# Final weighted sum of the two expert results shared over three engines, and finer waits on the broadcast smoothing factors

A Trainium2 kernel in raw Bass, reviewed for correctness before it was run.

## The reference

~~~python
import numpy as np
import jax
import jax.numpy as jnp
def _softmax(x, axis=-1):
    return jax.nn.softmax(x, axis=axis)
def _gelu(x):
    return jax.nn.gelu(x, approximate=True)
def _silu(x):
    return jax.nn.silu(x)
def _sigmoid(x):
    return jax.nn.sigmoid(x)
def _layernorm(x, axis=-1, eps=1e-05):
    m = jnp.mean(x, axis=axis, keepdims=True)
    v = jnp.var(x, axis=axis, keepdims=True)
    return (x - m) / jnp.sqrt(v + eps)
def _scatter_add(tgt, idx, src, axis=0):
    return tgt.at[idx].add(src)
def _segment_sum(src, seg, n):
    return jax.ops.segment_sum(src, seg, n)
kernel_name = 'mk_flamingo_gated_d1_seqx_r8_f01f62'
def setup_inputs(seed: int=0):
    np.random.seed(seed)
    _w = jnp.asarray
    def _rec_inputs():
        import jax
        import jax.numpy as jnp
        _rk = jax.random.key(seed)
        x = -0.000125 + 0.9999 * jax.random.normal(jax.random.fold_in(_rk, 1), (4, 256, 256), jnp.float32)
        _lenS = 256 - jax.random.randint(jax.random.fold_in(_rk, 7), (4,), 0, max(1, 256 // 4) + 1, jnp.int32)
        _lenS2 = 256 - jax.random.randint(jax.random.fold_in(_rk, 8), (4,), 0, max(1, 256 // 4) + 1, jnp.int32)
        fside_BxS2xS2_0 = -3.05549e-07 + 0.0199987 * jax.random.normal(jax.random.fold_in(_rk, 11), (4, 256, 256), jnp.float32)
        _ctx_1024P = jax.random.normal(jax.random.fold_in(_rk, 12), (4, 16, 128), jnp.float32)
        _ctx_1024c = jax.random.dirichlet(jax.random.fold_in(_rk, 512), 0.3 * jnp.ones((16,), jnp.float32), (4, 256))
        _ctx_1024t = jnp.einsum('bsk,bkd->bsd', _ctx_1024c, _ctx_1024P)
        _ctx_1024t = _ctx_1024t * jax.lax.rsqrt(jnp.mean(jnp.square(_ctx_1024t)) + 1e-12) * 0.953939
        ctx_1024 = 6.82029e-06 + 0.0200006 * (_ctx_1024t + 0.3 * jax.random.normal(jax.random.fold_in(_rk, 612), (4, 256, 128), jnp.float32))
        _g = jax.random.normal(jax.random.fold_in(_rk, 9001), (2, 1), jnp.float32)
        _g = jnp.sign(_g) * jnp.maximum(jnp.abs(_g), 1.0) + (_g == 0) * 1.0
        g_xattn = _g[0]
        g_ffn = _g[1]
        return (x, fside_BxS2xS2_0, ctx_1024, g_xattn, g_ffn)
    x, fside_BxS2xS2_0, ctx_1024, g_xattn, g_ffn = _rec_inputs()
    def _L0_xattn_setup():
        import jax, jax.numpy as jnp
        import numpy as np
        EPS = 1e-06
        QMAX = 127.0
        def _smooth_quant_linear(x, w):
            amax_x = jnp.max(jnp.abs(x), axis=0)
            amax_w = jnp.max(jnp.abs(w), axis=0)
            s = jnp.sqrt(jnp.maximum(amax_x, EPS) / jnp.maximum(amax_w, EPS))
            s = jnp.maximum(s, EPS)
            xs = x / s
            ws = w * s
            x_scale = jnp.maximum(jnp.max(jnp.abs(xs), axis=-1, keepdims=True), EPS) / QMAX
            w_scale = jnp.maximum(jnp.max(jnp.abs(ws), axis=-1, keepdims=True), EPS) / QMAX
            x_q = jnp.clip(jnp.round(xs / x_scale), -QMAX, QMAX)
            w_q = jnp.clip(jnp.round(ws / w_scale), -QMAX, QMAX)
            return x_q @ w_q.T * x_scale * w_scale.T
        def _expert_forward(xe, guw, dw):
            h = _smooth_quant_linear(xe, guw)
            gate, up = jnp.split(h, 2, axis=-1)
            a = jax.nn.silu(gate) * up
            return _smooth_quant_linear(a, dw)
        key = jax.random.key(seed)
        k1, k2, k3 = jax.random.split(key, 3)
        E, T, D, I = (8, 256, 256, 128)
        x = jax.random.normal(k1, (E, T, D), dtype=jnp.float32)
        gate_up_weight = jax.random.normal(k2, (E, 2 * I, D), dtype=jnp.float32) * 0.02
        down_weight = jax.random.normal(k3, (E, D, I), dtype=jnp.float32) * 0.02
        return {'x': x, 'gate_up_weight': gate_up_weight, 'down_weight': down_weight}
    _L0_xattn_all = _L0_xattn_setup()
    _L0_xattn_in = {k: v for k, v in _L0_xattn_all.items() if k in ()}
    del _L0_xattn_all
    def _L0_ffn_setup():
        import jax, jax.numpy as jnp
        import numpy as np
        B, S, H, I, E, K, R = (4, 128, 256, 896, 8, 2, 64)
        SCALING = 16.0 / 64.0
        key = jax.random.key(seed)
        ks = jax.random.split(key, 14)
        rn = lambda k, shape, sc: jax.random.normal(k, shape, jnp.float32) * sc
        x = rn(ks[0], (B, S, H), 1.0)
        expert_wealth = jnp.full((E,), 100.0, jnp.float32)
        conf_W = rn(ks[1], (E, H), 0.02)
        conf_b = ((jnp.arange(E) - E / 2.0) * 0.1).astype(jnp.float32)
        base_gate = rn(ks[2], (H, I), H ** (-0.5))
        base_up = rn(ks[3], (H, I), H ** (-0.5))
        base_down = rn(ks[4], (I, H), I ** (-0.5))
        gate_A = rn(ks[5], (E, H, R), H ** (-0.5))
        gate_B = rn(ks[6], (E, R, I), 0.01)
        up_A = rn(ks[7], (E, H, R), H ** (-0.5))
        up_B = rn(ks[8], (E, R, I), 0.01)
        down_A = rn(ks[9], (E, I, R), I ** (-0.5))
        down_B = rn(ks[10], (E, R, H), 0.01)
        return {'hidden_states': x, 'expert_wealth': expert_wealth, 'conf_W': conf_W, 'conf_b': conf_b, 'base_gate': base_gate, 'base_up': base_up, 'base_down': base_down, 'gate_A': gate_A, 'gate_B': gate_B, 'up_A': up_A, 'up_B': up_B, 'down_A': down_A, 'down_B': down_B}
    _L0_ffn_all = _L0_ffn_setup()
    _L0_ffn_in = {k: v for k, v in _L0_ffn_all.items() if k in ('expert_wealth', 'conf_W', 'conf_b', 'base_gate', 'base_up', 'base_down', 'gate_A', 'gate_B', 'up_A', 'up_B', 'down_A', 'down_B')}
    del _L0_ffn_all
    return {'x': x, 'fside_BxS2xS2_0': fside_BxS2xS2_0, 'ctx_1024': ctx_1024, 'g_xattn': g_xattn, 'g_ffn': g_ffn, 'L0_ffn_expert_wealth': _L0_ffn_in['expert_wealth'], 'L0_ffn_conf_W': _L0_ffn_in['conf_W'], 'L0_ffn_conf_b': _L0_ffn_in['conf_b'], 'L0_ffn_base_gate': _L0_ffn_in['base_gate'], 'L0_ffn_base_up': _L0_ffn_in['base_up'], 'L0_ffn_base_down': _L0_ffn_in['base_down'], 'L0_ffn_gate_A': _L0_ffn_in['gate_A'], 'L0_ffn_gate_B': _L0_ffn_in['gate_B'], 'L0_ffn_up_A': _L0_ffn_in['up_A'], 'L0_ffn_up_B': _L0_ffn_in['up_B'], 'L0_ffn_down_A': _L0_ffn_in['down_A'], 'L0_ffn_down_B': _L0_ffn_in['down_B']}
def reference(x, fside_BxS2xS2_0, ctx_1024, g_xattn, g_ffn, L0_ffn_expert_wealth, L0_ffn_conf_W, L0_ffn_conf_b, L0_ffn_base_gate, L0_ffn_base_up, L0_ffn_base_down, L0_ffn_gate_A, L0_ffn_gate_B, L0_ffn_up_A, L0_ffn_up_B, L0_ffn_down_A, L0_ffn_down_B):
    import jax
    import jax.numpy as jnp
    def _L0_xattn_ref(x, gate_up_weight, down_weight):
        import jax, jax.numpy as jnp
        import numpy as np
        EPS = 1e-06
        QMAX = 127.0
        def _smooth_quant_linear(x, w):
            amax_x = jnp.max(jnp.abs(x), axis=0)
            amax_w = jnp.max(jnp.abs(w), axis=0)
            s = jnp.sqrt(jnp.maximum(amax_x, EPS) / jnp.maximum(amax_w, EPS))
            s = jnp.maximum(s, EPS)
            xs = x / s
            ws = w * s
            x_scale = jnp.maximum(jnp.max(jnp.abs(xs), axis=-1, keepdims=True), EPS) / QMAX
            w_scale = jnp.maximum(jnp.max(jnp.abs(ws), axis=-1, keepdims=True), EPS) / QMAX
            x_q = jnp.clip(jnp.round(xs / x_scale), -QMAX, QMAX)
            w_q = jnp.clip(jnp.round(ws / w_scale), -QMAX, QMAX)
            return x_q @ w_q.T * x_scale * w_scale.T
        def _expert_forward(xe, guw, dw):
            h = _smooth_quant_linear(xe, guw)
            gate, up = jnp.split(h, 2, axis=-1)
            a = jax.nn.silu(gate) * up
            return _smooth_quant_linear(a, dw)
        return jax.vmap(_expert_forward)(x, gate_up_weight, down_weight)
    def _L0_ffn_ref(hidden_states, expert_wealth, conf_W, conf_b, base_gate, base_up, base_down, gate_A, gate_B, up_A, up_B, down_A, down_B):
        import jax, jax.numpy as jnp
        import numpy as np
        B, S, H, I, E, K, R = (4, 128, 256, 896, 8, 2, 64)
        SCALING = 16.0 / 64.0
        x = hidden_states
        conf = jax.nn.sigmoid(jnp.einsum('bsh,eh->bse', x, conf_W) + conf_b)
        bids = conf * expert_wealth
        top_bids, sel = jax.lax.top_k(bids, K)
        routing = jax.nn.softmax(top_bids, axis=-1)
        base_g = jnp.einsum('bsh,hi->bsi', x, base_gate)
        base_u = jnp.einsum('bsh,hi->bsi', x, base_up)
        out = jnp.zeros_like(x)
        for e in range(E):
            g = base_g + x @ gate_A[e] @ gate_B[e] * SCALING
            u = base_u + x @ up_A[e] @ up_B[e] * SCALING
            h = jax.nn.silu(g) * u
            oe = h @ base_down + h @ down_A[e] @ down_B[e] * SCALING
            we = jnp.sum(routing * (sel == e), axis=-1)
            out = out + we[..., None] * oe
        return out
    x = x + jnp.tanh(g_xattn[0]) * _L0_xattn_ref(_layernorm(x, axis=-1), fside_BxS2xS2_0, ctx_1024)
    x = x + jnp.tanh(g_ffn[0]) * _L0_ffn_ref(_layernorm(x, axis=-1), L0_ffn_expert_wealth, L0_ffn_conf_W, L0_ffn_conf_b, L0_ffn_base_gate, L0_ffn_base_up, L0_ffn_base_down, L0_ffn_gate_A, L0_ffn_gate_B, L0_ffn_up_A, L0_ffn_up_B, L0_ffn_down_A, L0_ffn_down_B)
    return x
_drawn_inputs = setup_inputs
def setup_inputs(seed=0):
    import zlib
    import numpy as np
    out = dict(_drawn_inputs(seed))
    spreads = {'L0_ffn_expert_wealth': (100.0, 0.6)}
    factors = {'fside_BxS2xS2_0': 5.904,
     'ctx_1024': 5.792,
     'L0_ffn_conf_W': 7.166,
     'L0_ffn_conf_b': 4.886,
     'L0_ffn_gate_A': 5.682,
     'L0_ffn_gate_B': 5.668,
     'L0_ffn_up_A': 5.858,
     'L0_ffn_up_B': 5.821,
     'L0_ffn_down_A': 5.927,
     'L0_ffn_down_B': 5.881}
    for name, (base, spread) in spreads.items():
        noise = np.random.default_rng([zlib.crc32(name.encode()), seed]).standard_normal(out[name].shape)
        drawn = base * np.exp(spread * noise) if base else spread * noise
        out[name] = jnp.asarray(drawn.astype(out[name].dtype))
    for name, factor in factors.items():
        out[name] = (out[name] * factor).astype(out[name].dtype)
    return out
~~~

## The kernel before

This version passed the check below.

Parts that the change does not touch are left out, as marked.

~~~python
from contextlib import ExitStack
import concourse.bass as bass
from concourse import mybir
ALU = mybir.AluOpType
ACT = mybir.ActivationFunctionType
F32 = mybir.dt.float32
F32R = mybir.dt.float32r
I32 = mybir.dt.int32
U32 = mybir.dt.uint32
BF16 = mybir.dt.bfloat16
AX_X = mybir.AxisListType.X
P = 128
EPS = 1e-6
LN_EPS = 1e-5
QMAX = 127.0
ROUND = 1.5 * 2.0 ** 23
BIG = 3.0e38
GE = 2
def pair_tiles(pairs, groups):
    return (pairs + groups * (P - 1)) // P
def products_of(m):
    def split_product(outs, hi, lo, whi, wlo, first, last):
# ... lines 23 to 31 left out
def build(nc, x, fside, ctxw, g_xattn, g_ffn, wealth, conf_W, conf_b,
          base_gate, base_up, base_down, gate_A, gate_B, up_A, up_B, down_A, down_B, xn, gun, yg, out):
    NB, S, H = x.shape
    I2 = ctxw.shape[2]
    E, _, R = gate_A.shape
    I = base_gate.shape[1]
    ER = E * R
    SCALING = 16.0 / 64.0
    TB = S // P
    NT = NB * TB
    HC, EC, IC = H // P, ER // P, I // P
    IH = I // 2
    K = 2
    NG = K * NT
    PAIRS = NG * P
    G = E // GE
    GR = GE * R
    PT = pair_tiles(PAIRS, G)
# ... lines 50 to 53 left out
    with stack:
        def sem(name):
            return stack.enter_context(nc.semaphore(name))
        def sb(name, shape, dt=F32, scope=stack):
            return scope.enter_context(nc.sbuf_tensor(name, shape, dt))
        def ps(name, shape, dt=F32, scope=stack):
            return scope.enter_context(nc.psum_tensor(name, shape, dt))
        xs_all = sb("x_resid", [P, NT, H])
        ident = sb("ident", [P, P])
        identb = sb("identb", [P, P], BF16)
# ... lines 64 to 71 left out
        RING, RW = 4, 512
# ... lines 73 to 76 left out
        mask = sb("mask", [P, PT, GE])
        share = sb("share", [P, K, NT])
        gates = sb("gates", [P, 2])
        base_scope = ExitStack()
# ... lines 81 to 191 left out
        with part3:
            yr = sb("yr", [P, K, NT, H], F32, part3)
        psum = ExitStack()
        with psum:
            A = [ps(f"bank{i}", [P, 512], F32, psum) for i in range(8)]
# ... lines 197 to 216 left out
        s_ratio, s_sq, s_srs = sem("s_ratio"), sem("s_sq"), sem("s_srs")
        s_diag, s_bc, s_smooth, s_am1, s_inv1 = sem("s_diag"), sem("s_bc"), sem("s_smooth"), sem("s_am1"), sem("s_inv1")
        s_scaled, s_clip, s_q1i, s_q1Tp, s_q1T = sem("s_scaled"), sem("s_clip"), sem("s_q1i"), sem("s_q1Tp"), sem("s_q1T")
        s_diagw, s_wbc, s_wrow, s_mm1, s_deq1 = sem("s_diagw"), sem("s_wbc"), sem("s_wrow"), sem("s_mm1"), sem("s_deq1")
        s_sg, s_a = sem("s_sg"), sem("s_a")
        s_ratio2, s_sq2, s_srs2 = sem("s_ratio2"), sem("s_sq2"), sem("s_srs2")
        s_diag2, s_bc2, s_smooth2, s_am2, s_inv2 = sem("s_diag2"), sem("s_bc2"), sem("s_smooth2"), sem("s_am2"), sem("s_inv2")
        s_scaled2, s_clip2, s_q2i, s_q2Tp, s_q2T = sem("s_scaled2"), sem("s_clip2"), sem("s_q2i"), sem("s_q2Tp"), sem("s_q2T")
        s_diagc, s_cbc, s_crow, s_mm2, s_deq2, s_x1 = sem("s_diagc"), sem("s_cbc"), sem("s_crow"), sem("s_mm2"), sem("s_deq2"), sem("s_x1")
        s_gate, s_sc2g = sem("s_gate"), sem("s_sc2g")
        s_bg, s_bu, s_bgc, s_buc = sem("s_bg"), sem("s_bu"), sem("s_bgc"), sem("s_buc")
        d_bn = [sem("d_bn0"), sem("d_bn1")]
        s_stat2, s_var2, s_std2, s_rstd2, s_x2 = sem("s_stat2"), sem("s_var2"), sem("s_std2"), sem("s_rstd2"), sem("s_x2")
        s_x2Tp, s_x2hi, s_x2lo, s_cWTp, s_cWT, s_confT, s_confTc, s_conf = sem("s_x2Tp"), sem("s_x2hi"), sem("s_x2lo"), sem("s_cWTp"), sem("s_cWT"), sem("s_confT"), sem("s_confTc"), sem("s_conf")
        s_logit, s_sig, s_bids, s_route, s_dif, s_share = sem("s_logit"), sem("s_sig"), sem("s_bids"), sem("s_route"), sem("s_dif"), sem("s_share")
        s_zero, s_warm, s_rounder = sem("s_zero"), sem("s_warm"), sem("s_rounder")
        s_before, s_onesb, s_iota = sem("s_before"), sem("s_onesb"), sem("s_iota")
        s_before0 = sem("s_before0")
        s_pickb, s_rank, s_atrow, s_attrib, s_sorted, s_plan = (sem("s_pickb"), sem("s_rank"), sem("s_atrow"), sem("s_attrib"),
                                                               sem("s_sorted"), sem("s_plan"))
        d_xin, d_y = sem("d_xin"), sem("d_y")
        d_bin = [sem("d_bin0"), sem("d_bin1")]
        s_gadd, s_uadd = sem("s_gadd"), sem("s_uadd")
        s_direct = sem("s_direct")
        s_xT, s_xhi, s_xlo = sem("s_xT"), sem("s_xhi"), sem("s_xlo")
        s_A, s_xac, s_xaT, s_xahi, s_xalo = sem("s_A"), sem("s_xac"), sem("s_xaT"), sem("s_xahi"), sem("s_xalo")
        s_g, s_u, s_silu, s_h = sem("s_g"), sem("s_u"), sem("s_silu"), sem("s_h")
        s_hT, s_hhi, s_hlo = sem("s_hT"), sem("s_hhi"), sem("s_hlo")
        s_Wd = sem("s_Wd")
        s_down, s_zc, s_zT, s_zhi, s_zlo, s_y, s_yc = (sem("s_downp"), sem("s_zc"), sem("s_zT"), sem("s_zhi"), sem("s_zlo"),
                                                       sem("s_y"), sem("s_yc"))
        d_rows = [sem(f"d_rows{b}") for b in range(NB)]
        s_out1, s_outr, d_out = sem("s_out1"), sem("s_outr"), sem("d_out")
        chunks = []
        def view(n):
            return raw[:, n % RING, :]
        def add(moves, hi, lo, width):
            chunks.append((moves, hi, lo, width))
        def add_rows(source, hi, lo):
            for i in range(2):
                cols = slice(i * IH, (i + 1) * IH)
                add([(view(len(chunks))[:, 0:IH], source[:, cols])], hi[:, cols], lo[:, cols], IH)
        for gu, w in enumerate((base_gate, base_up)):
            for c in range(HC):
                add_rows(w[c * P:(c + 1) * P, :], Wbase_hi[:, gu, c, :], Wbase_lo[:, gu, c, :])
        CH_BASE = len(chunks)
        for c in range(HC):
            for gu, w in enumerate((gate_A, up_A)):
                add([(view(len(chunks)).rearrange("p (e r) -> p e r", e=E), w[:, c * P:(c + 1) * P, :].rearrange("e h r -> h e r"))],
                    WA_hi[:, c, gu].rearrange("p g r -> p (g r)"), WA_lo[:, c, gu].rearrange("p g r -> p (g r)"), ER)
        CH_A = len(chunks)
        for gu, w in enumerate((gate_B, up_B)):
            for g in range(G):
                add_rows(w[GE * g:GE * (g + 1)].rearrange("e r i -> (e r) i"), WB_hi[:, gu, g, :], WB_lo[:, gu, g, :])
        CH_B = len(chunks)
        for c in range(IC):
            add([(view(len(chunks)).rearrange("p (e r) -> p e r", e=E), down_A[:, c * P:(c + 1) * P, :].rearrange("e i r -> i e r"))],
                WdA_hi[:, c].rearrange("p g r -> p (g r)"), WdA_lo[:, c].rearrange("p g r -> p (g r)"), ER)
        CH_DA = len(chunks)
        for g in range(0, G, 2):
            add([(view(len(chunks)).rearrange("p (g h) -> p g h", g=2), down_B[GE * g:GE * (g + 2)].rearrange("(g a) r h -> (a r) g h", a=GE))],
                WdB_hi[:, g:g + 2, :].rearrange("p g h -> p (g h)"), WdB_lo[:, g:g + 2, :].rearrange("p g h -> p (g h)"), 2 * H)
        CH_1 = len(chunks)
        for c0 in range(0, IC, 2):
            c1 = min(c0 + 2, IC)
            w = (c1 - c0) * H
            add([(view(len(chunks))[:, 0:w].rearrange("p (c h) -> p c h", h=H),
                  base_down[c0 * P:c1 * P, :].rearrange("(c p) h -> p c h", p=P))],
                Wd_hi[:, c0:c1, 0:H], Wd_lo[:, c0:c1, 0:H], w)
        NCH = len(chunks)
        landed = []
        for n in range(NCH):
            landed.append((landed[n - RING] if n >= RING else 0) + 16 * len(chunks[n][0]))
        PRE = NT - 2
        def results(b, k):
            g0 = (k * NT + TB * b) * P
            return yg[g0:g0 + TB * P, :].rearrange("(t p) h -> p t h", p=P)
        block = stack.enter_context(nc.Block())
        @block.sync
        def _(sp):
            xv = x.rearrange("b (j p) h -> p (b j) h", p=P)
            for b in range(NB):
                sp.dma_start(xs_all[:, 2 * b:2 * b + 2, :], xv[:, 2 * b:2 * b + 2, :]).then_inc(d_x[b], 16)
            for n, (moves, _, _, _) in enumerate(chunks):
                if n >= RING:
                    sp.wait_ge(s_wlo, n - RING + 1)
                for dst, src in moves:
                    sp.dma_start(dst, src).then_inc(d_raw[n % RING], 16)
            sp.wait_ge(d_y, 16 * PT)
            for b in range(NB):
                for k in range(K):
                    sp.dma_start(yr[:, k, TB * b:TB * (b + 1), :], results(b, k)).then_inc(d_rows[b], 16)
            ov = out.rearrange("b (j p) h -> b p j h", p=P)
            for b in range(NB):
                sp.wait_ge(s_outr, TB * (b + 1))
                sp.dma_start(ov[b], xs_all[:, TB * b:TB * (b + 1), :]).then_inc(d_out, 16)
            sp.wait_ge(d_out, 16 * NB)
        @block.gpsimd
        def _(pool):
            g = nc.gpsimd
            g.memset(ident[:, :], 0.0).then_inc(s_zero, 1)
            g.memset(ones[:, :], 1.0).then_inc(s_ones, 1)
            pool.wait_ge(s_zero, 1)
            g.affine_select(out=ident[:, :], in_=ident[:, :], compare_op=ALU.not_equal, fill=1.0, base=0,
                            pattern=[[-1, P]], channel_multiplier=1).then_inc(s_ident, 1)
            pool.wait_ge(s_ident, 1)
            g.tensor_copy(identb[:, :], ident[:, :]).then_inc(s_identb, 1)
            g.memset(before[:, :], 1.0).then_inc(s_before0, 1)
            pool.wait_ge(s_before0, 1)
            g.affine_select(out=before[:, :], in_=before[:, :], compare_op=ALU.is_ge, fill=0.0, base=-1,
                            pattern=[[1, P]], channel_multiplier=-1).then_inc(s_before, 1)
            pool.wait_ge(s_before, 1)
            g.tensor_copy(beforeb[:, :], before[:, :]).then_inc(s_before, 1)
            g.memset(onesb[:, :], 1.0).then_inc(s_onesb, 1)
            for i, value in enumerate((ROUND, -ROUND)):
                g.memset(rounder[:, i:i + 1], value).then_inc(s_rounder, 1)
            for e in range(E):
                g.memset(down[:, e:e + 1], float(E - e)).then_inc(s_down1, 1)
            g.iota(icol[:, :], pattern=[[1, P]], base=0, channel_multiplier=0).then_inc(s_iota, 1)
            g.iota(irow[:, :], pattern=[[1, 1]], base=0, channel_multiplier=1).then_inc(s_iota, 1)
            g.iota(ipad[:, :], pattern=[[P, PT]], base=PAIRS, channel_multiplier=1).then_inc(s_iota, 1)
            def split_lo(n):
                _, hi, lo, width = chunks[n]
                src = raw[:, n % RING, 0:width]
                if n >= CH_1:
                    src = src.rearrange("p (c h) -> p c h", h=H)
                pool.wait_ge(s_whi, n + 1)
                g.tensor_tensor(lo, src, hi, ALU.subtract).then_inc(s_wlo, 1)
            lo_done = [0]
# ... lines 346 to 352 left out
            lo(4)
            pool.wait_ge(s_srs, 4)
            for b in range(NB):
                for w in range(2):
                    if b >= 1:
                        pool.wait_ge(s_bc, 2 * b - 1 + w)
                    g.tensor_tensor(diag[:, 2 * w:2 * w + 2, :], ident[:, :].unsqueeze(1).to_broadcast([P, HC, P]),
                                    s_rs[:, w, b, :].unsqueeze(2).to_broadcast([P, HC, P]), ALU.mult).then_inc(s_diag, 1)
            lo(4)
            for b in range(NB):
                pool.wait_ge(s_inv1, b + 1)
                if b == 0:
                    pool.wait_ge(s_bc, 2 * NB)
                else:
                    pool.wait_ge(s_wbc, b)
                g.tensor_tensor(*spread(2, sc1[:, b, 2:4])).then_inc(s_diagw, 1)
                lo(2)
            for b in range(NB):
                pool.wait_ge(s_sg, b + 1)
                g.tensor_tensor(q2[:, b, 0:2, :], hq[:, b % 2, :, 0:I2], hq[:, b % 2, :, I2:2 * I2], ALU.mult).then_inc(s_a, 1)
            pool.wait_ge(s_wbc, NB)
            pool.wait_ge(s_srs2, 1)
            for b in range(NB):
                if b >= 1:
                    pool.wait_ge(s_bc2, b)
                g.tensor_tensor(*spread(2, s_rs2[:, :, b])).then_inc(s_diag2, 1)
            lo(2)
            for b in range(NB):
                pool.wait_ge(s_inv2, b + 1)
                if b == 0:
                    pool.wait_ge(s_bc2, NB)
                else:
                    pool.wait_ge(s_cbc, b)
                g.tensor_tensor(*spread(2, sc2[:, b, 2:4])).then_inc(s_diagc, 1)
                lo(1)
            lo(CH_1 - lo_done[0])
            def gather(j):
                if j:
                    pool.wait_ge(s_xT, j)
                g.indirect_dma_start(out=xin[:, :], out_offset=None, in_=xn,
                                     in_offset=bass.IndirectOffsetOnAxis(ap=tok[:, j:j + 1], axis=0)).then_inc(d_xin, 16)
            def gather_base(j):
                if j >= 3:
                    pool.wait_ge(s_gadd, j - 1)
                    pool.wait_ge(s_uadd, j - 1)
                g.indirect_dma_start(out=bin_[:, j % 2].rearrange("p a i -> p (a i)"), out_offset=None, in_=gun,
                                     in_offset=bass.IndirectOffsetOnAxis(ap=tok[:, j:j + 1], axis=0)).then_inc(d_bin[j % 2], 16)
            def scatter(j):
                pool.wait_ge(s_yc, j + 1)
                g.indirect_dma_start(out=yg, out_offset=bass.IndirectOffsetOnAxis(ap=dest[:, j:j + 1], axis=0),
                                     in_=yb[:, :], in_offset=None).then_inc(d_y, 16)
            pool.wait_ge(s_plan, 1)
            pool.wait_ge(d_xn, 16 * NB)
            pool.wait_ge(s_share, 3)
            gather(0)
            gather(1)
            for i in range(2):
                pool.wait_ge(d_bn[i], 16 * NT // 2)
            pool.wait_ge(s_direct, 1)
            gather_base(1)
            gather_base(2)
            for n in range(CH_1, NCH):
                split_lo(n)
            for j in range(1, PT + 3):
                if 2 <= j < PT:
                    gather(j)
                if 3 <= j < PT:
                    gather_base(j)
                if j >= 3:
                    scatter(j - 3)
        @block.scalar
        def _(act):
            a = nc.scalar
            wv = fside.rearrange("b (j p) h -> p b j h", p=P)
            cv = ctxw.rearrange("b (j p) h -> p b j h", p=P)
            for b in range(NB):
                a.dma_start(q1[:, 2:4, b, :], wv[:, b]).then_inc(d_w[b], 16)
            for b in range(NB):
                a.dma_start(q2[:, b, 2:4, :], cv[:, b]).then_inc(d_c, 16)
            a.dma_start(cW[:, :], conf_W).then_inc(d_small, 16)
            a.dma_start(rows[:, 0, :], conf_b.rearrange("(a e) -> a e", a=1).to_broadcast([P, E])).then_inc(d_small, 16)
            a.dma_start(rows[:, 1, :], wealth.rearrange("(a e) -> a e", a=1).to_broadcast([P, E])).then_inc(d_small, 16)
            a.dma_start(gin[:, 0:1], g_xattn.rearrange("(a e) -> a e", a=1).to_broadcast([P, 1])).then_inc(d_small, 16)
            a.dma_start(gin[:, 1:2], g_ffn.rearrange("(a e) -> a e", a=1).to_broadcast([P, 1])).then_inc(d_small, 16)
            def split(count, end=CH_1):
                for _ in range(count):
                    if done[0] >= end:
                        break
                    n = done[0]
                    _, hi, _, width = chunks[n]
                    src = raw[:, n % RING, 0:width]
                    if n >= CH_1:
                        src = src.rearrange("p (c h) -> p c h", h=H)
                    act.wait_ge(d_raw[n % RING], landed[n])
                    a.copy(hi, src).then_inc(s_whi, 1)
                    done[0] += 1
            done = [0]
            act.wait_ge(s_var, 1)
            a.activation(rstd[:, :], mv[:, :, 1], ACT.Sqrt).then_inc(s_std, 1)
# ... lines 452 to 467 left out
            for step in range(NB + 2):
                if step < NB:
                    for i in range(4):
                        act.wait_ge(s_inv1, step + 1)
                        a.activation(q1[:, i, step, :], q1[:, i, step, :], ACT.Identity, scale=inv1[:, step, i:i + 1],
                                     bias=rounder[:, 0:1]).then_inc(s_scaled, 1)
                b = step - 1
# ... lines 475 to 489 left out
            for step in range(NB + 2):
                if step < NB:
                    for i in range(4):
                        act.wait_ge(s_inv2, step + 1)
                        a.activation(q2[:, step, i, :], q2[:, step, i, :], ACT.Identity, scale=inv2[:, step, i:i + 1],
                                     bias=rounder[:, 0:1]).then_inc(s_scaled2, 1)
                b = step - 1
# ... lines 497 to 518 left out
            def base_out(t):
                for gu, (made, copied, pp) in enumerate(((s_bg, s_bgc, pG), (s_bu, s_buc, pU))):
                    act.wait_ge(made, t + 1)
                    if t >= 2 and gu == 0:
# ... lines 523 to 540 left out
            act.wait_ge(s_dif, 1)
            a.activation(share[:, 0, :], dif[:, :], ACT.Sigmoid).then_inc(s_share, 1)
            a.activation(share[:, 1, :], dif[:, :], ACT.Sigmoid, scale=-1.0).then_inc(s_share, 1)
            for t in range(3, PRE):
                split(3)
# ... lines 546 to 594 left out
                    down_A_group(j - 1, 1, g)
                if not last:
                    x_hi(j + 1)
                silu(j)
                if not last:
                    xa_hi(j + 1)
            x_hi(0)
            base_out(PRE)
            xa_hi(0, first=True)
            for t in range(PRE + 1, NT):
                base_out(t)
            for i in range(2):
                act.wait_ge(d_bn[i], 16 * NT // 2)
            split(NCH - CH_1, NCH)
            tile(0, back=False, back2=False)
            tile(1, back2=False)
            tile(2, back3=False)
            with act.Fori(3, PT - 1) as j:
                tile(j)
            tile(PT - 1, last=True)
            g = group(PT - 1)
            h_hi(PT - 1)
            z_hi(PT - 2)
            down_A_group(PT - 1, 0, g)
            down_A_group(PT - 1, 1, g)
            z_hi(PT - 1)
        @block.vector
        def _(dve):
            v = nc.vector
            chains = [0]
            s_chain = sem("s_chain")
            def link(ins):
                ins.then_inc(s_chain, 1)
                chains[0] += 1
                dve.wait_ge(s_chain, chains[0])
            for t in range(NT):
                dve.wait_ge(d_x[t // TB], 16)
                v.bn_stats(bst[:, t, :], xs_all[:, t, :]).then_inc(s_stat, 1)
            for t in range(NT):
                dve.wait_ge(s_stat, t + 1)
                ins = v.bn_aggr(mv[:, t, :], bst[:, t, :])
            link(ins)
            v.tensor_scalar(mv[:, :, 1], mv[:, :, 1], LN_EPS, None, ALU.add).then_inc(s_var, 1)
            for b in range(NB):
                dve.wait_ge(s_wT, b + 1)
                v.tensor_reduce(amx[:, 1, b, :], A[4 + b][:, :].rearrange("p (c s) -> p c s", c=HC), AX_X, ALU.max,
                                apply_absolute_value=True).then_inc(s_wamax, 1)
            dve.wait_ge(s_std, 1)
            v.reciprocal(rstd[:, :], rstd[:, :]).then_inc(s_rstd, 1)
            dve.wait_ge(s_rstd, 1)
            for t in range(NT):
                v.tensor_scalar(q1[:, t % TB, t // TB, :], xs_all[:, t, :], mv[:, t, 0:1], rstd[:, t:t + 1],
                                ALU.subtract, ALU.mult).then_inc(s_xn, 1)
            for b in range(NB):
                dve.wait_ge(s_xT1, b + 1)
                v.tensor_reduce(amx[:, 0, b, :], A[b][:, :].rearrange("p (c s) -> p c s", c=HC), AX_X, ALU.max,
                                apply_absolute_value=True).then_inc(s_xamax, 1)
            dve.wait_ge(s_xamax, NB)
            dve.wait_ge(s_wamax, NB)
            v.tensor_scalar(amx[:, :, :, :], amx[:, :, :, :], EPS, None, ALU.max).then_inc(s_srs, 1)
            dve.wait_ge(s_srs, 1)
            v.reciprocal(tmp8[:, :, :], amx[:, 1]).then_inc(s_srs, 1)
            dve.wait_ge(s_srs, 2)
            v.tensor_tensor(tmp8[:, :, :], amx[:, 0], tmp8[:, :, :], ALU.mult).then_inc(s_ratio, 1)
            for b in range(NB):
                dve.wait_ge(s_cT, b // 2 + 1)
                v.tensor_reduce(amx2[:, 1, b:b + 1], A[6 + b // 2][:, (b % 2) * S:(b % 2 + 1) * S], AX_X, ALU.max,
                                apply_absolute_value=True).then_inc(s_camax, 1)
            dve.wait_ge(s_sq, 1)
            v.tensor_scalar(s_rs[:, 1], s_rs[:, 1], EPS, None, ALU.max).then_inc(s_srs, 1)
            dve.wait_ge(s_srs, 3)
            v.reciprocal(s_rs[:, 0], s_rs[:, 1]).then_inc(s_srs, 1)
            dve.wait_ge(s_srs, 4)
            def smooth(b):
                dve.wait_ge(s_bc, 2 * b + 2)
                dve.wait_ge(s_xn, NT)
                dve.wait_ge(d_w[b], 16)
                for w in range(2):
                    qv = q1[:, 2 * w:2 * w + 2, b, :]
                    v.tensor_tensor(qv, qv, A[b][:, w * H:(w + 1) * H].unsqueeze(1).to_broadcast([P, 2, H]), ALU.mult).then_inc(s_smooth, 1)
                dve.wait_ge(s_smooth, 2 * b + 2)
                v.tensor_reduce(am1[:, b, :], q1[:, :, b, :], AX_X, ALU.max, apply_absolute_value=True).then_inc(s_am1, 1)
                dve.wait_ge(s_am1, b + 1)
                scales(am1[:, b, :], inv1[:, b, :], sc1[:, b, :], s_inv1, b)
            def scales(am, inv, sc, s_inv, b):
                link(v.tensor_scalar(am, am, EPS, None, ALU.max))
                v.tensor_scalar(sc, am, 1.0 / QMAX, None, ALU.mult)
                link(v.reciprocal(inv, am))
                v.tensor_scalar(inv, inv, QMAX, None, ALU.mult).then_inc(s_inv, 1)
            def clip1(b):
                dve.wait_ge(s_scaled, 4 * b + 4)
                qf = q1[:, :, b, :]
                v.tensor_scalar(qf, qf, ROUND + QMAX, ROUND - QMAX, ALU.min, ALU.max).then_inc(s_clip, 1)
            def q1T_copy(b):
                dve.wait_ge(s_q1Tp, b + 1)
                if b >= 2:
                    dve.wait_ge(s_mm1, b - 1)
                v.tensor_copy(q1T[:, b % 2].rearrange("p a c s -> p (a c s)"), Ab[b % 2][:, :]).then_inc(s_q1T, 1)
            def deq1(b):
                dve.wait_ge(s_mm1, b + 1)
                dve.wait_ge(s_wrow, b + 1)
                if b >= 2:
                    dve.wait_ge(s_a, b - 1)
                for j in range(TB):
                    ins = v.scalar_tensor_tensor(out=hq[:, b % 2, j, :], in0=A[4 + b % 2][:, j * S:(j + 1) * S],
# ... lines 700 to 737 left out
            def x1_norm(b):
# ... lines 739 to 741 left out
                for t in range(TB * b, TB * (b + 1)):
                    v.tensor_scalar(q1[:, t % TB, t // TB, :], xs_all[:, t, :], mv2[:, t, 0:1], rstd2[:, t:t + 1],
                                    ALU.subtract, ALU.mult).then_inc(s_x2, 1)
            def x2_lo(b):
# ... lines 746 to 748 left out
            def x1_rows(b):
# ... lines 750 to 756 left out
                dve.wait_ge(s_deq2, b + 1)
                xv_ = xs_all[:, 2 * b:2 * b + 2, :]
                v.tensor_tensor(xv_, xv_, hq[:, b % 2], ALU.add).then_inc(s_x1, 1)
                dve.wait_ge(s_x1, b + 1)
                for t in range(TB * b, TB * (b + 1)):
                    ins = v.bn_stats(bst2[:, t, :], xs_all[:, t, :])
                link(ins)
                for t in range(TB * b, TB * (b + 1)):
                    ins = v.bn_aggr(mv2[:, t, :], bst2[:, t, :])
                link(ins)
                vs = mv2[:, TB * b:TB * (b + 1), 1]
                v.tensor_scalar(vs, vs, LN_EPS, None, ALU.add).then_inc(s_var2, 1)
            for step in range(NB + 5):
                if step < NB:
# ... lines 771 to 789 left out
            dve.wait_ge(d_small, 80)
            v.tensor_tensor(bids[:, :, :], A[4][:, 0:NT * E].rearrange("p (t e) -> p t e", t=NT), row(0), ALU.add).then_inc(s_logit, 1)
            dve.wait_ge(s_sig, 1)
            dve.wait_ge(s_down1, E)
            down_b = down[:, :].unsqueeze(1).to_broadcast([P, NT, E])
            link(v.tensor_tensor(bids[:, :, :], bids[:, :, :], row(1), ALU.mult))
            for k in range(K):
# ... lines 797 to 801 left out
                if k == 0:
                    link(v.scalar_tensor_tensor(out=bids[:, :, :], in0=pick[:, k], scalar=-BIG, in1=bids[:, :, :],
                                                op0=ALU.mult, op1=ALU.add))
                else:
                    v.tensor_tensor(dif[:, :], best[:, 0, :], best[:, 1, :], ALU.subtract).then_inc(s_dif, 1)
            pick_ = pick[:, :, :, :].rearrange("p k t (g a) -> p (k t) g a", a=GE)
            link(v.tensor_reduce(gp[:, :, :], pick_, AX_X, ALU.add))
            v.tensor_copy(pickb[:, :, :], gp[:, :, :]).then_inc(s_pickb, 1)
            v.tensor_reduce(par[:, :], pick_[:, :, :, 1], AX_X, ALU.add)
            dve.wait_ge(s_iota, 3)
            v.tensor_copy(fcol[:, :], icol[:, :])
# ... lines 813 to 816 left out
            CNT = NG * G
            def floor_of(out_, in_, plus):
                link(v.tensor_scalar(out_, in_, 1.0 / P, plus - 0.5 + 0.5 / P, ALU.mult, ALU.add))
                link(v.tensor_scalar(out_, out_, ROUND, ROUND, ALU.add, ALU.subtract))
            floor_of(tiles_g[:, :], A[7][:, CNT:CNT + G], 1.0 - 1.0 / P)
            link(v.tensor_copy(csum[:, 0, G:2 * G], tiles_g[:, :]))
            for i, d in enumerate((1, 2)):
                link(v.tensor_tensor(csum[:, i + 1, G:2 * G], csum[:, i, G:2 * G], csum[:, i, G - d:2 * G - d], ALU.add))
            ends = csum[:, 2, G:2 * G]
            link(v.tensor_tensor(start_g[:, :], ends, tiles_g[:, :], ALU.subtract))
            link(v.scalar_tensor_tensor(out=place[:, :, :], in0=start_g[:, :].unsqueeze(1).to_broadcast([P, NG, G]), scalar=float(P),
                                        in1=A[7][:, 0:CNT].rearrange("p (g e) -> p g e", g=NG), op0=ALU.mult, op1=ALU.add))
            link(v.tensor_tensor(place[:, :, :], place[:, :, :], gp[:, :, :], ALU.mult))
            link(v.tensor_reduce(placef[:, :], place[:, :, :], AX_X, ALU.add))
            floor_of(ptile[:, :], placef[:, :], 0.0)
            link(v.scalar_tensor_tensor(out=prow[:, :], in0=ptile[:, :], scalar=-float(P), in1=placef[:, :], op0=ALU.mult, op1=ALU.add))
            v.tensor_tensor(atrow[:, :, :], prow[:, :].unsqueeze(2).to_broadcast([P, NG, P]),
                            fcol[:, :].unsqueeze(1).to_broadcast([P, NG, P]), ALU.is_equal).then_inc(s_atrow, 1)
# ... lines 835 to 841 left out
            link(v.tensor_tensor(past[:, :, :], fcol[0:1, 0:PT].unsqueeze(2).to_broadcast([1, PT, G]),
                                 ends[0:1].unsqueeze(1).to_broadcast([1, PT, G]), ALU.is_ge))
            link(v.tensor_reduce(gidf[:, :], past[:, :, :], AX_X, ALU.add))
            link(v.tensor_scalar(gidf[:, :], gidf[:, :], float(G - 1), None, ALU.min))
            v.tensor_copy(gid[:, :], gidf[:, :])
            dve.wait_ge(s_sorted, 1)
            link(v.tensor_copy(sorted_[:, :, :], A[6][:, 0:4 * PT].rearrange("p (a j) -> p a j", a=4)))
            v.tensor_scalar(mask[:, :, 1], sorted_[:, 2, :], SCALING, None, ALU.mult)
            v.tensor_scalar(mask[:, :, 0], sorted_[:, 2, :], -SCALING, SCALING, ALU.mult, ALU.add)
            link(v.scalar_tensor_tensor(out=destf[:, :], in0=sorted_[:, 0, :], scalar=float(P), in1=sorted_[:, 1, :],
                                        op0=ALU.mult, op1=ALU.add))
            link(v.tensor_tensor(sorted_[:, 3, :], sorted_[:, 3, :], fpad[:, :], ALU.mult))
            link(v.tensor_tensor(destf[:, :], destf[:, :], fpad[:, :], ALU.add))
            link(v.tensor_tensor(destf[:, :], destf[:, :], sorted_[:, 3, :], ALU.subtract))
            link(v.tensor_copy(dest[:, :], destf[:, :]))
            v.tensor_scalar(tok[:, :], dest[:, :], NT * P - 1, None, ALU.bitwise_and).then_inc(s_plan, 1)
            dve.wait_ge(s_share, 2)
            v.tensor_scalar(share[:, :, :], share[:, :, :], gates[:, 1:2], None, ALU.mult).then_inc(s_share, 1)
            dve.wait_ge(s_plan, 1)
            dve.wait_ge(s_share, 3)
# ... lines 862 to 889 left out
            def g_add(j, slot, first=False):
# ... lines 891 to 895 left out
                dve.wait_ge(s_h, j)
                v.tensor_tensor(halves(gb[:, :]), pG[:, :, 0:IH], halves(bin_[:, slot, 0, :]), ALU.add).then_inc(s_gadd, 1)
            def u_add(j, slot, first=False):
                dve.wait_ge(s_u, j + 1)
# ... lines 900 to 902 left out
                dve.wait_ge(s_hT, j)
                v.tensor_tensor(halves(hbuf[:, :]), pU[:, :, 0:IH], halves(bin_[:, slot, 1, :]), ALU.add).then_inc(s_uadd, 1)
            def h_mul(j):
                dve.wait_ge(s_silu, j + 1)
# ... lines 907 to 933 left out
                if not last:
                    xa_mask(j + 1)
                    xa_lo(j + 1)
                if back:
                    z_mask(j - 1, not back2)
            x_lo(0)
            xa_mask(0, True)
            xa_lo(0)
            for i in range(2):
                dve.wait_ge(d_bn[i], 16 * NT // 2)
            tile(0, 0, back=False, back2=False)
            tile(1, 1, back2=False)
            tile(2, 0, back3=False)
            tile(3, 1)
            with dve.Fori(4, PT - 2, 2) as j:
                tile(j, 0)
                tile(j + 1, 1)
            tile(PT - 1, (PT - 1) % 2, last=True)
            z_lo(PT - 2)
            h_lo(PT - 1)
            y_copy(PT - 2)
            z_mask(PT - 1)
            z_lo(PT - 1)
            y_copy(PT - 1)
            for b in range(NB):
                dve.wait_ge(d_rows[b], 16 * K)
                for k, done in enumerate((s_out1, s_outr)):
                    for t in range(TB * b, TB * (b + 1)):
                        if k:
                            dve.wait_ge(s_out1, t + 1)
                        v.scalar_tensor_tensor(out=xs_all[:, t, :], in0=yr[:, k, t, :], scalar=share[:, k, t:t + 1],
                                               in1=xs_all[:, t, :], op0=ALU.mult, op1=ALU.add).then_inc(done, 1)
        @block.tensor
        def _(pe):
            m = nc.tensor
            pe.wait_ge(s_ident, 1)
            pe.wait_ge(s_identb, 1)
            pe.wait_ge(s_ones, 1)
            for b in range(NB):
                pe.wait_ge(d_w[b], 16)
                for c in range(HC):
                    for j in range(TB):
                        ins = m.transpose(A[4 + b][:, c * S + j * P:c * S + (j + 1) * P], q1[:, 2 + j, b, c * P:(c + 1) * P], ident[:, :])
                ins.then_inc(s_wT, 1)
            for b in range(NB):
                pe.wait_ge(s_xn, TB * (b + 1))
                for c in range(HC):
                    for j in range(TB):
                        ins = m.transpose(A[b][:, c * S + j * P:c * S + (j + 1) * P], q1[:, j, b, c * P:(c + 1) * P], ident[:, :])
                ins.then_inc(s_xT1, 1)
            for b in range(NB):
                pe.wait_ge(d_c, 16 * NB)
                pe.wait_ge(s_wamax, NB)
                for j in range(TB):
                    ins = m.transpose(A[6 + b // 2][:, (b % 2) * S + j * P:(b % 2) * S + (j + 1) * P], q2[:, b, 2 + j, :], ident[:, :])
                if b % 2:
                    ins.then_inc(s_cT, 1)
            pe.wait_ge(s_xamax, NB)
            for b in range(NB):
                for w in range(2):
                    pe.wait_ge(s_diag, 2 * b + w + 1)
                    m.matmul(A[b][:, w * H:(w + 1) * H], ones[:, :], diag[:, 2 * w:2 * w + 2, :].rearrange("p a q -> p (a q)"),
                             start=True, stop=True).then_inc(s_bc, 1)
            pe.wait_ge(s_camax, NB)
            def products1(b):
# ... lines 999 to 1085 left out
            def base(t):
                b, q = t // TB, slice((t % TB) * P, (t % TB + 1) * P)
                for gu, (made, copied) in enumerate(((s_bg, s_bgc), (s_bu, s_buc))):
                    if t >= 1:
                        pe.wait_ge(copied, t)
# ... lines 1091 to 1113 left out
            CNT = NG * G
# ... lines 1115 to 1222 left out
            xa_T(0)
            for gu, copied in enumerate((s_bgc, s_buc)):
                pe.wait_ge(copied, NT)
                for c in range(HC):
# ... lines 1227 to 1241 left out
_INS = ['x', 'fside_BxS2xS2_0', 'ctx_1024', 'g_xattn', 'g_ffn', 'L0_ffn_expert_wealth', 'L0_ffn_conf_W', 'L0_ffn_conf_b',
        'L0_ffn_base_gate', 'L0_ffn_base_up', 'L0_ffn_base_down', 'L0_ffn_gate_A', 'L0_ffn_gate_B', 'L0_ffn_up_A',
        'L0_ffn_up_B', 'L0_ffn_down_A', 'L0_ffn_down_B']
def kernel(**inputs):
# ... lines 1246 to 1251 left out
    for name in _INS:
        a = _np.ascontiguousarray(inputs[name])
        arrays[f"in_{name}_dram"] = a
        args.append(nc.dram_tensor(f"in_{name}_dram", a.shape, _mybir.dt.from_np(a.dtype), kind="ExternalInput").ap())
# ... lines 1256 to 1258 left out
    for name, rows, cols in (("normed", tokens, shape[2]), ("base_products", tokens, 2 * inputs['L0_ffn_base_gate'].shape[1]),
                             ("results", pairs + 128 * tiles, shape[2])):
        args.append(nc.dram_tensor(name, [rows, cols], _mybir.dt.float32, kind="Internal").ap())
    args.append(nc.dram_tensor("out_0_dram", shape, _mybir.dt.from_np(_np.dtype('float32')), kind="ExternalOutput").ap())
# ... lines 1263 to 1266 left out
~~~

## The change

The tail of the kernel adds two share-weighted expert results to the residual. It used to run entirely on VectorE as two dependent passes. Now ScalarE scales the second result in place while VectorE folds in the first, and the closing addition alternates between GpSimd (even batches) and VectorE (odd batches), with one semaphore per batch releasing the output DMA. In the first quantised linear, `smooth` now waits for each half of the broadcast factors separately, so the activation half can start before the weight half has been produced.

~~~diff
--- before.py
+++ after.py
@@ -245,9 +245,10 @@
         s_Wd = sem("s_Wd")
         s_down, s_zc, s_zT, s_zhi, s_zlo, s_y, s_yc = (sem("s_downp"), sem("s_zc"), sem("s_zT"), sem("s_zhi"), sem("s_zlo"),
                                                        sem("s_y"), sem("s_yc"))
         d_rows = [sem(f"d_rows{b}") for b in range(NB)]
-        s_out1, s_outr, d_out = sem("s_out1"), sem("s_outr"), sem("d_out")
+        s_out1, s_second, d_out = sem("s_out1"), sem("s_second"), sem("d_out")
+        s_sum = [sem(f"s_sum{b}") for b in range(NB)]
         chunks = []
         def view(n):
             return raw[:, n % RING, :]
         def add(moves, hi, lo, width):
@@ -307,9 +308,9 @@
                 for k in range(K):
                     sp.dma_start(yr[:, k, TB * b:TB * (b + 1), :], results(b, k)).then_inc(d_rows[b], 16)
             ov = out.rearrange("b (j p) h -> b p j h", p=P)
             for b in range(NB):
-                sp.wait_ge(s_outr, TB * (b + 1))
+                sp.wait_ge(s_sum[b], 1)
                 sp.dma_start(ov[b], xs_all[:, TB * b:TB * (b + 1), :]).then_inc(d_out, 16)
             sp.wait_ge(d_out, 16 * NB)
         @block.gpsimd
         def _(pool):
@@ -419,8 +420,13 @@
                 if 3 <= j < PT:
                     gather_base(j)
                 if j >= 3:
                     scatter(j - 3)
+            for b in range(0, NB, 2):
+                pool.wait_ge(s_out1, TB * (b + 1))
+                pool.wait_ge(s_second, TB * (b + 1))
+                bt = slice(TB * b, TB * (b + 1))
+                g.tensor_tensor(xs_all[:, bt, :], xs_all[:, bt, :], yr[:, 1, bt, :], ALU.add).then_inc(s_sum[b], 1)
         @block.scalar
         def _(act):
             a = nc.scalar
             wv = fside.rearrange("b (j p) h -> p b j h", p=P)
@@ -617,8 +623,11 @@
             z_hi(PT - 2)
             down_A_group(PT - 1, 0, g)
             down_A_group(PT - 1, 1, g)
             z_hi(PT - 1)
+            for t in range(NT):
+                act.wait_ge(d_rows[t // TB], 16 * K)
+                a.activation(yr[:, 1, t, :], yr[:, 1, t, :], ACT.Copy, scale=share[:, 1, t:t + 1]).then_inc(s_second, 1)
         @block.vector
         def _(dve):
             v = nc.vector
             chains = [0]
@@ -665,12 +674,12 @@
             dve.wait_ge(s_srs, 3)
             v.reciprocal(s_rs[:, 0], s_rs[:, 1]).then_inc(s_srs, 1)
             dve.wait_ge(s_srs, 4)
             def smooth(b):
-                dve.wait_ge(s_bc, 2 * b + 2)
                 dve.wait_ge(s_xn, NT)
                 dve.wait_ge(d_w[b], 16)
                 for w in range(2):
+                    dve.wait_ge(s_bc, 2 * b + 1 + w)
                     qv = q1[:, 2 * w:2 * w + 2, b, :]
                     v.tensor_tensor(qv, qv, A[b][:, w * H:(w + 1) * H].unsqueeze(1).to_broadcast([P, 2, H]), ALU.mult).then_inc(s_smooth, 1)
                 dve.wait_ge(s_smooth, 2 * b + 2)
                 v.tensor_reduce(am1[:, b, :], q1[:, :, b, :], AX_X, ALU.max, apply_absolute_value=True).then_inc(s_am1, 1)
@@ -956,14 +965,16 @@
             z_lo(PT - 1)
             y_copy(PT - 1)
             for b in range(NB):
                 dve.wait_ge(d_rows[b], 16 * K)
-                for k, done in enumerate((s_out1, s_outr)):
-                    for t in range(TB * b, TB * (b + 1)):
-                        if k:
-                            dve.wait_ge(s_out1, t + 1)
-                        v.scalar_tensor_tensor(out=xs_all[:, t, :], in0=yr[:, k, t, :], scalar=share[:, k, t:t + 1],
-                                               in1=xs_all[:, t, :], op0=ALU.mult, op1=ALU.add).then_inc(done, 1)
+                for t in range(TB * b, TB * (b + 1)):
+                    v.scalar_tensor_tensor(out=xs_all[:, t, :], in0=yr[:, 0, t, :], scalar=share[:, 0, t:t + 1],
+                                           in1=xs_all[:, t, :], op0=ALU.mult, op1=ALU.add).then_inc(s_out1, 1)
+                if b % 2:
+                    dve.wait_ge(s_out1, TB * (b + 1))
+                    dve.wait_ge(s_second, TB * (b + 1))
+                    bt = slice(TB * b, TB * (b + 1))
+                    v.tensor_tensor(xs_all[:, bt, :], xs_all[:, bt, :], yr[:, 1, bt, :], ALU.add).then_inc(s_sum[b], 1)
         @block.tensor
         def _(pe):
             m = nc.tensor
             pe.wait_ge(s_ident, 1)
~~~

## The check

The check is the build for the chip, then a run in the instruction-level simulator with its race detector on. The run must end, and the outputs must be finite and agree with the reference within bounds. The ways it can end:

A. it passes
B. a data race: two accesses to the same memory (SBUF, PSUM or DRAM) that nothing orders, a PSUM bank conflict among them
C. a semaphore race: a wait that different increments can meet, or an increment or clear that is not ordered with a wait and can change what the wait sees
D. deadlock or hang: instructions wait on each other for ever, whether the build finds the cycle, the simulator stops, or the run times out
E. NaN or inf turns up in an output or on the way
F. wrong values: finite, but they differ from the reference by more than the check allows
G. a read of memory that was never written or still holds another tile's data, or an access out of bounds
H. the build refuses the kernel: no space, an operand or instruction that the hardware rules do not allow, or a check of the builder such as low-precision accumulation
I. the chip stops the program with an error

## The review, before the run

Sizes: NB=4, TB=2, NT=8, K=2, H=S=256, PAIRS=2048, G=4, PT=19.

**Tail, second result.** SP writes `yr` and increments `d_rows[b]` by 16 for each of two DMAs. ScalarE waits `16 * K` = 32, the full total, before scaling `yr[:, 1, t, :]` in place. While folding in the first result VectorE reads only `yr[:, 0, t, :]`, so there the two engines touch disjoint bytes; its closing addition waits for `s_second`. Safe.

**Tail, `share`.** In the tail, ScalarE reads `share[:, 1, t:t + 1]` with no wait there on VectorE's gate multiply. The order is transitive: GpSimd waits `s_share` at 3 before its gathers, the scatters raise `d_y`, SP waits `16 * PT`, and SP's loads raise `d_rows`. Safe.

**Tail, sum.** `s_second` and `s_out1` each have one producer, and each reaches 8. The consumers wait for 2, 4, 6 or 8 according to batch. GpSimd handles b=0 and 2, VectorE handles b=1 and 3, on disjoint slices of `xs_all`. Both wait for both producers. Each `s_sum[b]` gets exactly one increment, and SP waits for 1 before storing. Safe.

**Deadlock.** GpSimd reaches its new waits only after issuing every scatter. VectorE and ScalarE need `d_rows`, which needs only those scatters. ScalarE's tail needs nothing from the new additions. No cycle.

**Legality and numerics.** The GpSimd operands are SBUF. `ACT.Copy` with a `[P,1]` scale and no tensor bias looks legal. Any change in the fp32 rounding of the product is negligible. The net gain is four semaphores.

**`smooth`.** This place deserves the least trust. The old code waited `s_bc` at `2 * b + 2` before touching `A[b]`. The new code waits `2 * b + 1 + w` inside the loop. For w=0 it therefore proceeds after the first of two matmuls.

PE issues, per b, `m.matmul(A[b][:, w * H:(w + 1) * H], ones[:, :], ...)` for w=0 and then w=1. Each bank is `[P, 512]` fp32, so it holds 2 KiB per partition. Columns 0:256 and 256:512 are the two halves of the same bank on the same 128 partitions. The bytes are disjoint, but the bank is shared.

For b=0, `s_bc` reaches 1 and VectorE starts reading `A[0][:, 0:256]`. PE's next matmul writes `A[0][:, 256:512]` and waits only for `s_diag` at 2. GpSimd makes `diag` for (0,1) without waiting for VectorE. The other waits in `smooth`, `s_xn` and `d_w[b]`, do not follow the second matmul. Nothing orders the read against the write.

The overlap is also likely in time. The VectorE multiply covers 2×256 fp32 elements at one per cycle, over 0.5 µs. The second `diag` half is a 256-element GpSimd operation started right after the first, and its matmul follows. At roughly half a microsecond per step, the second matmul falls within the read of the first half.

The Trainium skill's PSUM page says that a TensorE write and a VectorE read in one bank and quadrant collide even at disjoint columns, and that ordering must be by bank, not by address. Elsewhere the code waits for whole banks: `s_cT` is raised only on odd b, after both halves of a bank. The old wait gave the same protection here.

For later b, VectorE is probably late enough that both matmuls have finished, but nothing in `smooth` guarantees it. The w=1 read is safe, since it waits for `2 * b + 2`.

The remaining doubt is whether the detector tests PSUM by bank or only by byte range. A byte-only test would let this pass with right values, since both matmuls use `start=True, stop=True` and nothing accumulates across the halves.

Chances: A 17%, B 75%, C 2%, D 1%, E 0.5%, F 1%, G 1%, H 2%, I 0.5%.

Forecast: B

## The result

The version failed with a data race.

~~~text
PsumBankConflict: PSUM bank conflict (core 0): DVE READ(bank0) and the earlier PE WRITE(bank0) both use PSUM bank 0, partitions 0-31, and nothing orders them: the earlier instruction is PE instruction #42 and engine DVE is only synchronized with PE instructions through #41. Two engines may not access one 2048-byte PSUM bank within the same 32-partition quadrant at the same time, reads included and whether or not their bytes overlap (here partitions 0-127 on PE and 0-127 on DVE): the bank is one single-ported RAM per partition and the hardware does not arbitrate. On trn2 the NEFF runs to completion and NRT reports TRAINIUM_NC_ERROR_TYPE_PSUM_COLLISION (NRT_EXEC_COMPLETED_WITH_ERR, code 1004), a colliding read can return corrupted data and a colliding Activation or DVE write is mostly dropped; measured for every pairing of a PE write, an Activation read or write and a DVE read or write in one block, clean across quadrants and across banks. Order the two with a semaphore wait, or put them on different banks. (neuron-cc's scheduler fences such pairs, in a pass concourse does not run; Tile serializes the accesses to each PSUM bank.)
Prior Instruction I-1883 :  PE Matmult wait:S[s_diag]>=2 out=[dt.float32@bank0_set+256:[[512, 128], [1, 256]]] in=[dt.float32@diag_set+256:[[512, 128], [1, 256]], dt.float32@ones_set:[[128, 128], [1, 128]]] start_tensor_calc=True stop_tensor_calc=True tile_size=(128, 128) tile_position=(0, 0)  update:S[s_bc]++1
Current Instruction I-1192 : DVE TensorTensor wait:S[s_bc]>=1 out=[dt.float32@q1_set:[[4096, 128], [1024, 2], [1, 256]]] in=[dt.float32@q1_set:[[4096, 128], [1024, 2], [1, 256]], dt.float32@bank0_set:[[512, 128], [0, 2], [1, 256]]] op=AluOpType.mult  update:S[s_smooth]++1
~~~

## The repair

A later version passed the same check. Against the failing version:

~~~diff
--- before.py
+++ after.py
@@ -361,19 +361,19 @@
                                     s_rs[:, w, b, :].unsqueeze(2).to_broadcast([P, HC, P]), ALU.mult).then_inc(s_diag, 1)
             lo(4)
             for b in range(NB):
                 pool.wait_ge(s_inv1, b + 1)
                 if b == 0:
                     pool.wait_ge(s_bc, 2 * NB)
                 else:
                     pool.wait_ge(s_wbc, b)
                 g.tensor_tensor(*spread(2, sc1[:, b, 2:4])).then_inc(s_diagw, 1)
-                lo(2)
+                lo(1 if b < 2 else 3)
             for b in range(NB):
                 pool.wait_ge(s_sg, b + 1)
                 g.tensor_tensor(q2[:, b, 0:2, :], hq[:, b % 2, :, 0:I2], hq[:, b % 2, :, I2:2 * I2], ALU.mult).then_inc(s_a, 1)
             pool.wait_ge(s_wbc, NB)
             pool.wait_ge(s_srs2, 1)
             for b in range(NB):
                 if b >= 1:
                     pool.wait_ge(s_bc2, b)
                 g.tensor_tensor(*spread(2, s_rs2[:, :, b])).then_inc(s_diag2, 1)
@@ -669,22 +669,22 @@
                 dve.wait_ge(s_cT, b // 2 + 1)
                 v.tensor_reduce(amx2[:, 1, b:b + 1], A[6 + b // 2][:, (b % 2) * S:(b % 2 + 1) * S], AX_X, ALU.max,
                                 apply_absolute_value=True).then_inc(s_camax, 1)
             dve.wait_ge(s_sq, 1)
             v.tensor_scalar(s_rs[:, 1], s_rs[:, 1], EPS, None, ALU.max).then_inc(s_srs, 1)
             dve.wait_ge(s_srs, 3)
             v.reciprocal(s_rs[:, 0], s_rs[:, 1]).then_inc(s_srs, 1)
             dve.wait_ge(s_srs, 4)
             def smooth(b):
+                dve.wait_ge(s_bc, 2 * b + 2)
                 dve.wait_ge(s_xn, NT)
                 dve.wait_ge(d_w[b], 16)
                 for w in range(2):
-                    dve.wait_ge(s_bc, 2 * b + 1 + w)
                     qv = q1[:, 2 * w:2 * w + 2, b, :]
                     v.tensor_tensor(qv, qv, A[b][:, w * H:(w + 1) * H].unsqueeze(1).to_broadcast([P, 2, H]), ALU.mult).then_inc(s_smooth, 1)
                 dve.wait_ge(s_smooth, 2 * b + 2)
                 v.tensor_reduce(am1[:, b, :], q1[:, :, b, :], AX_X, ALU.max, apply_absolute_value=True).then_inc(s_am1, 1)
                 dve.wait_ge(s_am1, b + 1)
                 scales(am1[:, b, :], inv1[:, b, :], sc1[:, b, :], s_inv1, b)
             def scales(am, inv, sc, s_inv, b):
                 link(v.tensor_scalar(am, am, EPS, None, ALU.max))
                 v.tensor_scalar(sc, am, 1.0 / QMAX, None, ALU.mult)
~~~

## Which parts matter

Each of these was run through the same check:

- only the part of the repair at lines 370 to 370 (from `lo(2)`) of the failing version: failed with a data race, as before
- only the part of the repair at lines 678 to 678 (from `dve.wait_ge(s_xn, NT)`) of the failing version: passed the check
- only the part of the repair at lines 681 to 681 (from `dve.wait_ge(s_bc, 2 * b + 1 + w)`) of the failing version: failed with a data race ("PsumBankConflict: PSUM bank conflict (core 0): PE WRITE(bank0) and the earlier DVE READ(bank0) both use PSUM bank 0, partitions 0-31, and nothing orders them: the earlier instruction is DVE instruction #45 and engine PE is only synchronized with DVE instructions through #43. Two engines may not access one 2048-byte PSUM bank within the same 32-partition quadrant at the same time, reads included and whether or not their bytes overlap (here partitions 0-127 on DVE and 0-127 on PE): the bank is one single-ported RAM per partition and the hardware does not a")

## Why

The fault is in the new waits inside `smooth`. The old code took `dve.wait_ge(s_bc, 2 * b + 2)` before it touched `A[b]`. The changed code takes `dve.wait_ge(s_bc, 2 * b + 1 + w)` inside the loop, so for b=0, w=0 VectorE goes ahead when `s_bc` is 1.

`s_bc` rises once per matmul, and PE issues two per batch into `A[b][:, w * H:(w + 1) * H]`. With H=256 these are the two halves of one `[P, 512]` fp32 tensor, which is one 2048-byte bank on all partitions. At `s_bc` = 1 only the first half is finished.

The second matmul waits for `s_diag` at 2. GpSimd makes that entry after `pool.wait_ge(s_srs, 4)`, which VectorE satisfied before `smooth`. Neither the matmul nor the read waits for the other.

The message shows this pair. The PE instruction waits `S[s_diag]>=2` and writes `bank0_set+256`. The DVE instruction waits `S[s_bc]>=1` and reads `bank0_set` from its start.

The numbers fit too. In the printed code PE issues 16 + 16 + 8 = 40 transposes first. Counted from 1, with waits not counted, the two matmuls of b=0 are #41 and #42. VectorE is synchronized through #41 and conflicts with #42. The bytes are disjoint; the bank is not.

The part runs settle the repair:

- Restoring `dve.wait_ge(s_bc, 2 * b + 2)` ahead of the loop passes alone. The per-half waits left below it are then already satisfied. Both matmuls of the batch have finished before the first read, so this is a real ordering and cures the fault.
- Removing `dve.wait_ge(s_bc, 2 * b + 1 + w)` alone still fails, because no `s_bc` wait is left in `smooth`. The message now names a PE write against an earlier DVE read, #45. Counting the printed VectorE instructions, #43 is the reciprocal that brings `s_srs` to 4. If `smooth(0)` comes next, #44 and #45 are its two reads. That start of the step loop is among the omitted lines, so the identification is an inference. In the full repair this deletion only removes redundant waits.
- The change from `lo(2)` to `lo(1 if b < 2 else 3)` alone fails as before. It keeps the total of 8 and moves weight-splitting work on GpSimd. It has nothing to do with the race.

The rewritten tail is untouched by the repair, and the run that passed contains it. So the in-place scaling on ScalarE, the alternating additions and `s_sum` are not at fault in this check.

Not settled: whether batches 1 to 3 would also have been reported. The message names one pair, and the lines that place the later `smooth` calls are left out. Putting the two halves in different banks would keep the early start. The message suggests different banks as a remedy, but this is not run.

## On a chip

It could do harm on a chip. The Trainium skill's PSUM page reports that a TensorE write overlapping a VectorE read in one bank and quadrant raises a collision error, even at disjoint columns, with the run ending in status 1004, and that colliding reads mostly return wrong data. Nothing shown says how often the two instructions would overlap in time on silicon.

## The review in hindsight

The forecast was right and named the exact pair. The deciding step was to see that columns 0:256 and 256:512 of `A[b]` are one bank, and then to ask what orders the read at `s_bc` 1 against the second matmul: "Nothing orders the read against the write." The open doubt, whether the detector works by bank or by bytes, is closed by the message, which says the conflict holds "whether or not their bytes overlap".

Two statements were loose. "GpSimd makes `diag` for (0,1) without waiting for VectorE" is not literally true: `pool.wait_ge(s_srs, 4)` stands before that loop, and VectorE raises `s_srs`. That wait is met before `smooth`, so it does not order the read, and the conclusion stands.

The timing estimate also pictured the matmul falling within a read already begun. The message lists the PE write as the earlier instruction. The missing order was sufficient evidence, and the estimate was not needed.

## What to carry to other kernels

When a wait on a PSUM producer is split so that a reader can start on part of a tensor, check whether the parts share a bank and a quadrant. If they do, each access by another engine to that bank and quadrant must be ordered before or after the read, as disjoint columns do not separate two engines. Look for a semaphore that orders the specific pair: here the wait for 1 covered the first matmul only, and waiting for 2 passed.
